# A change to a kernel

A Trainium2 kernel in raw Bass. Each change is traced through the code before it is run; then its result is given, and at the end why.

## The kernel

This version passes the check below. Parts that the changes do not touch are left out, as marked.

~~~python
from contextlib import ExitStack
import concourse.bass as bass
from concourse import mybir
P = 128
HALF = 512
NH = 8
HD = 32
DI = NH * HD
NS = 32
TAPS = 3
NEG = -1.0e30
EPS = 1e-5
# ... lines 13 to 18 left out
def hybrid_kernel(nc, x, ln_w, ln_b, in_w, conv_w, conv_b, A_log, D, dt_bias, rms_w, out_w,
# ... lines 20 to 22 left out
    NC = L // P
    NT = B * NC
    E, HF, _ = w1.shape
    RH = HH // 2
    CB = 2 * NS
# ... lines 28 to 31 left out
    with ctx:
# ... lines 33 to 36 left out
        psum = ctx.enter_context(nc.psum_tensor("psum", [P, 8 * HALF], F32))
        bank = [psum[:, i * HALF:(i + 1) * HALF] for i in range(8)]
        def psum_pair(i, width):
            return psum[:, i * HALF:i * HALF + width]
        ident = sb("ident", [P, P])
# ... lines 42 to 82 left out
        with scan:
# ... lines 84 to 88 left out
            G = NT
# ... lines 90 to 115 left out
            BC = sb1("BC", [NS, 2, 2, L])
            zs = sb1("zs", [P, NC, DI])
            thz = sb1("thz", [P, 2 * DI])
# ... lines 119 to 132 left out
            tok = sb1("tok", [P, 4, DI + NS])
            Ldec = sb1("Ldec", [P, 2, NH, P])
            edec = sb1("edec", [NS, 2, NC * NH])
            totals = sb1("totals", [NS, NC * NH])
            ones_col = sb1("ones_col", [P, 1])
            xdt = sb1("xdt", [P, 2, DI])
# ... lines 139 to 142 left out
            Xd = sb1("Xd", [P, 2, DI])
            S = sb1("S", [NS, 2, DI])
            faded = sb1("faded", [NS, DI])
            y1 = sb1("y1", [P, 4, DI])
            ysq = sb1("ysq", [P, DI])
# ... lines 148 to 157 left out
            out_nat = acc[:, 1, 0:DI]
            names = """x_in stx_ready mvx_ready vx_ready rstd_ready xt_ready tb_ready xn_ready proj_ready pad_copied
                zproj_ready z_tanh zs_ready dtproj_ready dtabs_ready dte_ready dtln_ready dA_ready acs_ready nacs_ready eacs_ready
                conv_done tap_scaled tap_added th_made th_ready xs_ready thc_made thc_ready bcs_ready bc_ready resid_T resid_ready
                tok_ready tok_copied seg_ready decay_ready gl_ready xd_ready xdt_ready st_ready state_ready y_ready y_drained
                to_end_ready shift_ready yg_ready ssq_ready ms_ready rs_ready b6_ready yT_copied t_ready t_drained mv_ready ve_ready rs2_ready lnx_ready
                xnT_copied dve_step pool_step pad_zero s_faded edec_ready sums_apart chooser""".split()
            s = {n: scan_sems.enter_context(nc.semaphore(n)) for n in names}
            def need(engine, name, count):
                if count > 0:
                    engine.wait_ge(s[name], count)
            T9 = TAPS * TAPS
            FIRST = 2 - 2 * NC
            LAST = G + 7
            def front(step):
                return step // NC + 1, step // NC + 2, step % NC
            def has(n):
                return 0 <= n < B
            with nc.Block() as block:
                @block.sync
                def _(sp):
# ... lines 179 to 204 left out
                    sp.wait_ge(s["y_ready"], (B - 1) * NC)
# ... lines 206 to 208 left out
                def _(pool):
                    g_ = nc.gpsimd
                    g_.memset(ident[:, :], 1.0).then_inc(s["pool_step"], 1)
# ... lines 212 to 220 left out
                    for m in (ident, ident_bf):
# ... lines 222 to 237 left out
                    def deviation(n):
                        pool.wait_ge(s["mvx_ready"], 2 * (n + 1))
                        need(pool, "xt_ready", 2 * n)
                        g_.tensor_tensor(rstd[:, :], mvx[:, :, 1], epst[:, 0:1].to_broadcast([P, NC]), ALU.add).then_inc(s["vx_ready"], 1)
# ... lines 242 to 247 left out
                    def fade(g):
# ... lines 249 to 251 left out
                        pool.wait_ge(s["state_ready"], g)
                        g_.tensor_tensor(faded[:, :].rearrange("p (h d) -> p h d", d=HD),
                                         S[:, g % 2, :].rearrange("p (h d) -> p h d", d=HD),
                                         edec[:, (g // NC) % 2, g % NC * NH:(g % NC + 1) * NH].unsqueeze(2).to_broadcast([NS, NH, HD]), ALU.mult).then_inc(s["s_faded"], 1)
                    def add_taps(n, taps):
                        for tap in taps:
# ... lines 258 to 260 left out
                            if tap == 1:
                                need(pool, "bcs_ready", n)
                                g_.tensor_tensor(accC[:, :], tapC[:, 0, :], tapC[:, 1, :], ALU.add).then_inc(s["tap_added"], 2)
                            else:
                                pool.wait_ge(s["tap_added"], n * T9 + tap)
                                g_.tensor_tensor(accC[:, :], accC[:, :], tapC[:, tap % 3, :], ALU.add).then_inc(s["tap_added"], 1)
                    def silu_x(n, m):
                        pool.wait_ge(s["th_ready"], 2 * n + m + 1)
                        need(pool, "y_ready", (n - 1) * NC)
# ... lines 270 to 280 left out
                    def chunk_in(g):
                        n, c = g // NC, g % NC
                        pool.wait_ge(s["tok_copied"], g + 1)
                        need(pool, "y_ready", g - 1)
                        need(pool, "xd_ready", g - 1)
                        xs3 = tok[:, g % 4, 0:DI].rearrange("p (h d) -> p h d", d=HD)
# ... lines 287 to 289 left out
                    def chunk_end(g):
                        pool.wait_ge(s["to_end_ready"], g + 1)
                        pool.wait_ge(s["xdt_ready"], g + 1)
                        need(pool, "st_ready", g - 1)
                        g_.tensor_tensor(Xd[:, g % 2, :].rearrange("p (h d) -> p h d", d=HD),
# ... lines 295 to 301 left out
                    def chunk_rs(g):
                        pool.wait_ge(s["ssq_ready"], g + 1)
                        need(pool, "t_drained", g - 3)
                        g_.tensor_tensor(rs[:, g % 4:g % 4 + 1], ssq[:, g % 4:g % 4 + 1], epst[:, :], ALU.add).then_inc(s["ms_ready"], 1)
                        pool.wait_ge(s["ms_ready"], g + 1)
                        g_.tensor_tensor(rs[:, g % 4:g % 4 + 1], rs[:, g % 4:g % 4 + 1], mhalf[:, :], ALU.pow).then_inc(s["rs_ready"], 1)
                    def chunk_rs2(g):
                        pool.wait_ge(s["mv_ready"], g + 1)
                        need(pool, "lnx_ready", g - 3)
                        g_.tensor_tensor(rs2[:, g % 4:g % 4 + 1], mv[:, g % 4, 1:2], epst[:, :], ALU.add).then_inc(s["ve_ready"], 1)
# ... lines 312 to 314 left out
                    for step in range(FIRST, LAST):
                        n, nn, j = front(step)
                        if 0 <= step - 3 < G:
                            chunk_rs(step - 3)
                        if 0 <= step - 1 < G:
                            chunk_end(step - 1)
                        if 0 <= step < G:
                            chunk_in(step)
                        if 0 <= step - 2 < G:
                            chunk_gate(step - 2)
                        if 0 <= step - 1 < G:
                            fade(step - 1)
                        if 0 <= step - 4 < G:
                            chunk_rs2(step - 4)
                        if has(n):
# ... lines 330 to 337 left out
                        if has(nn) and j == 5:
                            deviation(nn)
                @block.tensor
                def _(pe):
# ... lines 342 to 344 left out
                    for j in range(5):
# ... lines 346 to 348 left out
                        t.transpose(bank[j % 2][:, 0:n], in_nat[0:n, j, :], ident[0:n, 0:n]).then_inc(setup_T, 1)
                    for j in range(2):
                        pe.wait_ge(setup_copied, 4 + j)
                        t.transpose(bank[(5 + j) % 2][:, 0:P], out_nat[:, j * P:(j + 1) * P], ident[:, :]).then_inc(setup_T, 1)
# ... lines 353 to 359 left out
                    def turn_back(n, hf):
                        spare_free("xn_ready", 2 * n + hf + 1)
                        pe.wait_ge(s["xt_ready"], 2 * n + hf + 1)
                        for j in range(4):
                            last = t.transpose(spare[:, j * P:(j + 1) * P], xt[:, 4 * hf + j, :], ident[:, :])
                        last.then_inc(s["tb_ready"], 1)
                    def residual(n, hf):
                        spare_free("resid_ready", 2 * n + hf + 1)
                        pe.wait_ge(s["x_in"], 16 * (n + 1))
                        for j in range(4):
                            c = 4 * hf + j
                            last = t.transpose(spare[:, j * P:(j + 1) * P], x_in_sb[:, c * P:(c + 1) * P], ident[:, :])
                        last.then_inc(s["resid_T"], 1)
                    def project(n, u):
# ... lines 374 to 377 left out
                        t.matmul(spare[0:w, :], inT[:, DI + m * P:DI + m * P + w], xn[:, n % 2, hf * HALF:(hf + 1) * HALF],
                                 start=True, stop=True).then_inc(s["proj_ready"], 1)
                    def project_dt(n):
                        need(pe, "state_ready", states[0])
                        need(pe, "nacs_ready", n)
                        pe.wait_ge(s["xn_ready"], 2 * (n + 1))
                        for c in range(NC):
                            last = t.matmul(bank[5][:, DI + c * NH:DI + (c + 1) * NH], xn[:, n % 2, c * P:(c + 1) * P], inT[:, 576:584],
                                            start=True, stop=True)
                        last.then_inc(s["dtproj_ready"], 1)
                    def cumulate(n):
                        need(pe, "state_ready", states[0])
                        pe.wait_ge(s["dA_ready"], n + 1)
                        t.matmul(bank[5][:, DI:DI + NC * NH], upto[:, :], dA[:, n % 2, 0:NC * NH], start=True, stop=True)
                        t.matmul(bank[5][0:NS, DI + NC * NH:DI + 2 * NC * NH], ones_col[:, 0:1].to_broadcast([P, NS]), dA[:, n % 2, 0:NC * NH],
                                 start=True, stop=True)
                        t.matmul(bank[5][:, 384:512], dA[:, n % 2, :], upto[:, :], start=True, stop=True).then_inc(s["acs_ready"], 1)
                    def project_z(n, u):
                        spare_free("zs_ready", 4 * n + u + 1)
                        pe.wait_ge(s["xn_ready"], 2 * (n + 1))
                        for k in range(2):
                            c = 2 * u + k
                            last = t.matmul(spare[:, k * DI:(k + 1) * DI], xn[:, n % 2, c * P:(c + 1) * P], inT[:, 0:DI],
# ... lines 401 to 403 left out
                    def chunk_in(g):
                        n, c = g // NC, g % NC
                        sl = slice(c * P, (c + 1) * P)
                        pb = bank[g % 2]
                        if c == 0:
                            pe.wait_ge(s["xs_ready"], 2 * (n + 1))
                            pe.wait_ge(s["bc_ready"], 4 * (n + 1))
                        need(pe, "gl_ready", g - 1)
                        for m in range(2):
                            t.transpose(pb[:, m * P:(m + 1) * P], xsC[:, n % 2, m, sl], ident[:, :])
                        t.transpose(pb[:, DI:DI + NS], BC[:, n % 2, 0, sl], ident[0:NS, 0:NS])
                        t.matmul(pb[:, 384:512], BC[:, n % 2, 0, sl], BC[:, n % 2, 1, sl], start=True, stop=True).then_inc(s["tok_ready"], 1)
                    def chunk_seg(g):
                        n, c = g // NC, g % NC
                        if c == 0:
                            pe.wait_ge(s["sums_apart"], n + 1)
                        need(pe, "decay_ready", g)
                        for j in range(2):
                            seg = bank[2 + j][:, :].rearrange("p (h q) -> p h q", q=P)
                            t.matmul(seg, ident_bf[:, :], mask_after[:, :].unsqueeze(1).to_broadcast([P, 4, P]), start=True, stop=False)
                            t.matmul(seg, halves[:, n % 2, :], minus_one[:, c, 4 * j:4 * j + 4].unsqueeze(2).to_broadcast([P, 4, P]),
                                     start=False, stop=False)
                            last = t.matmul(seg, group_ones[:, 2 * c + j:2 * c + j + 1].to_broadcast([P, P]), apart[:, n % 2, :, :], start=False, stop=True)
                        last.then_inc(s["seg_ready"], 1)
                    def chunk_turn(step):
                        need(pe, "yT_copied", min(step - 3, G))
                        need(pe, "xnT_copied", min(step - 6, G))
                        need(pe, "t_drained", min(step - 3, G))
                        if 0 <= step - 3 < G:
                            g = step - 3
                            pe.wait_ge(s["yg_ready"], g + 1)
                            for j in range(2):
                                last = t.transpose(bank[6][:, j * P:(j + 1) * P], y1[:, g % 4, j * P:(j + 1) * P], ident[:, :])
                        if 0 <= step - 6 < G:
                            g = step - 6
                            pe.wait_ge(s["lnx_ready"], g + 1)
                            last = t.transpose(bank[6][:, 256:384], xnt[:, g % 2, :], ident[:, :])
                        last.then_inc(s["b6_ready"], 1)
                    def chunk_out(g):
                        pe.wait_ge(s["yT_copied"], g + 1)
                        need(pe, "xnT_copied", g - 2)
                        for j in range(2):
                            last = t.matmul(bank[6][:, 384:512], yT[:, g % 2, j, :], outT[:, j, :], start=(j == 0), stop=(j == 1))
                        last.then_inc(s["t_ready"], 1)
                    def chunk_y(g):
                        n, c = g // NC, g % NC
                        sl = slice(c * P, (c + 1) * P)
                        pe.wait_ge(s["xd_ready"], g + 1)
                        need(pe, "state_ready", g)
# ... lines 453 to 460 stand in the diff
                        for h in range(NH):
                            if h % 4 == 0:
                                m = h // 4
                                t.matmul(bank[4][:, DI + m * P:DI + (m + 1) * P], xsC[:, n % 2, m, sl], skip_w[:, m, :], start=True, stop=False)
                            last = t.matmul(bank[4][:, DI + h * HD:DI + (h + 1) * HD], Ldec[:, g % 2, h, :],
                                            xdt[:, g % 2, h * HD:(h + 1) * HD], start=False, stop=(h % 4 == 3))
                        if c:
                            last = t.matmul(bank[4][:, 0:DI], BC[:, n % 2, 1, sl], S[:, g % 2, :], start=True, stop=True)
                        last.then_inc(s["y_ready"], 1)
                    small_drained = [None, 0]
                    for step in range(FIRST, LAST):
                        n, nn, j = front(step)
                        if 0 <= step < G:
                            chunk_in(step)
                        if 3 <= step < G + 6:
                            chunk_turn(step)
                        if 0 <= step < G:
                            chunk_seg(step)
                        if has(n):
                            if j == 0:
                                project(n, 2)
                            if j == 1:
                                project(n, 4)
                            if j == 4:
                                project_z(n, 0)
                            if j == 5:
                                project_z(n, 1)
                        if has(n - 1) and j == 3:
                            project_z(n - 1, 2)
                        if has(nn):
                            if j == 2:
                                residual(nn, 0)
                            if j == 6:
                                turn_back(nn, 0)
                            if j == 7:
                                project(nn, 0)
                        if 0 <= step - 3 < G:
                            chunk_out(step - 3)
                        small = None
                        if has(n):
                            if j == 0:
                                project_dt(n)
                                small = ("dtabs_ready", n + 1)
                            if j == 3:
                                cumulate(n)
                                small = ("nacs_ready", n + 1)
                        if 0 <= step - 1 < G:
                            chunk_y(step - 1)
                        if small:
                            small_drained[:] = small
                        if has(n):
# ... lines 512 to 515 left out
                        if has(n - 1) and j == 3:
                            project_z(n - 1, 3)
                        if has(nn):
                            if j == 2:
                                residual(nn, 1)
                            if j == 6:
                                turn_back(nn, 1)
                            if j == 7:
                                project(nn, 1)
                @block.scalar
                def _(act):
                    a_ = nc.scalar
                    act.wait_ge(consts_in, 16 * N_CONST)
                    a_.activation(aexp[:, :], alog[:, :], ACT.Exp).then_inc(a_exp, 1)
# ... lines 530 to 533 left out
                    def turned_back(n, hf):
                        act.wait_ge(s["tb_ready"], 2 * n + hf + 1)
                        need(act, "zproj_ready", 4 * (n - 1))
                        a_.activation(xn[:, n % 2, hf * HALF:(hf + 1) * HALF], spare, ACT.Identity, scale=lnw[:, 0:1], bias=lnb[:, 0:1]
                                      ).then_inc(s["xn_ready"], 1)
                    def normalise(n, hf):
                        act.wait_ge(s["shift_ready"], n + 1)
                        need(act, "tb_ready", 2 * (n - 1) + hf + 1)
                        for c in range(4 * hf, 4 * hf + 4):
                            last = a_.activation(xt[:, c, :], t_all[:, n * NC + c, :], ACT.Identity, scale=rstd[:, c:c + 1],
                                                 bias=shift[:, c:c + 1])
                        last.then_inc(s["xt_ready"], 1)
                    def residual(n, hf):
                        act.wait_ge(s["resid_T"], 2 * n + hf + 1)
                        a_.activation(t_all[:, n * NC + 4 * hf:n * NC + 4 * hf + 4, :].rearrange("p a q -> p (a q)"), spare, ACT.Copy
                                      ).then_inc(s["resid_ready"], 1)
                    def pad_copy(n, u):
                        m, hf = u // 2, u % 2
                        act.wait_ge(s["proj_ready"], 6 * n + u + 1)
                        if m < 2:
                            if hf == 0:
                                need(act, "conv_done", 2 * (n - 1) + m + 1)
                            a_.activation(pad[:, m, 0:(HH + 2) * PITCH].rearrange("p (h w) -> p h w", w=PITCH)
                                          [:, 1 + hf * RH:1 + (hf + 1) * RH, 1:1 + WW],
                                          spare.rearrange("p (h w) -> p h w", w=WW), ACT.Copy).then_inc(s["pad_copied"], 1)
                        else:
# ... lines 560 to 563 left out
                            a_.activation(padC3[(1 - hf) * CB:(2 - hf) * CB, (RH + 1) * hf:(RH + 1) * hf + 1, 1:1 + WW],
                                          rows_[:, edge:edge + 1, :], ACT.Copy)
                            a_.activation(padC3[hf * CB:(hf + 1) * CB, 1:1 + RH, 1:1 + WW], rows_, ACT.Copy
                                          ).then_inc(s["pad_copied"], 1)
                    def weigh(n, taps):
                        for tap in taps:
                            r, c0 = tap // TAPS, tap % TAPS
                            win = padC[:, r * PITCH + c0:r * PITCH + c0 + WINC]
                            if tap == 0:
                                act.wait_ge(s["pad_copied"], 6 * (n + 1))
                                need(act, "tap_added", n * T9)
                                a_.activation(tapC[:, 0, :], win, ACT.Identity, scale=cw[:, 2, 0:1], bias=cb[:, 2:3]
                                              ).then_inc(s["tap_scaled"], 1)
                            else:
                                need(act, "tap_added", n * T9 + max(tap - 2, 0))
                                a_.activation(tapC[:, tap % 3, :], win, ACT.Copy, scale=cw[:, 2, tap:tap + 1]
                                              ).then_inc(s["tap_scaled"], 1)
                    def tanh_x(n, m):
                        act.wait_ge(s["conv_done"], 2 * n + m + 1)
                        need(act, "xs_ready", 2 * n + m)
                        a_.activation(th[:, :].rearrange("p (h w) -> p h w", w=WW),
                                      acc[:, m, :].rearrange("p (h w) -> p h w", w=PITCH)[:, :, 0:WW], ACT.Tanh
                                      ).then_inc(s["th_made"], 1)
                        act.wait_ge(s["th_made"], 2 * n + m + 1)
                        a_.activation(th[:, :], th[:, :], ACT.Identity, bias=1.0).then_inc(s["th_ready"], 1)
                    def tanh_bc(n):
                        act.wait_ge(s["tap_added"], T9 * (n + 1))
                        need(act, "bcs_ready", n)
                        a_.activation(thC[:, :].rearrange("p (h w) -> p h w", w=WW),
                                      accC[:, :].rearrange("p (h w) -> p h w", w=PITCH)[:, :, 0:WW], ACT.Tanh
                                      ).then_inc(s["thc_made"], 1)
                        act.wait_ge(s["thc_made"], n + 1)
                        a_.activation(thC[:, :], thC[:, :], ACT.Identity, bias=1.0).then_inc(s["thc_ready"], 1)
                    def spread_bc(n):
                        act.wait_ge(s["bcs_ready"], n + 1)
                        need(act, "y_ready", (n - 1) * NC)
                        for half in range(2):
                            for k in range(2):
                                a_.activation(BC[:, n % 2, k, half * HALF:(half + 1) * HALF],
                                              bcs[half * CB + k * NS:half * CB + (k + 1) * NS, :], ACT.Copy).then_inc(s["bc_ready"], 1)
                    def soft_plus(n):
                        act.wait_ge(s["dtabs_ready"], n + 1)
                        a_.activation(dte[:, :], dta[:, :], ACT.Exp, scale=-1.0).then_inc(s["dte_ready"], 1)
                        act.wait_ge(s["dte_ready"], n + 1)
                        need(act, "dA_ready", n)
                        a_.activation(dtl[:, :], dte[:, :], ACT.Ln, bias=1.0).then_inc(s["dtln_ready"], 1)
                    def decay_in(n):
                        act.wait_ge(s["nacs_ready"], n + 1)
                        need(act, "y_drained", (n - 1) * NC)
                        a_.activation(eAcs[:, n % 2, :], nAcs[:, n % 2, :], ACT.Exp, scale=-1.0).then_inc(s["eacs_ready"], 1)
                        need(act, "s_faded", (n - 1) * (NC - 1))
                        a_.activation(edec[:, n % 2, :], totals[:, :], ACT.Exp).then_inc(s["edec_ready"], 1)
                    def tanh_z(n, u):
                        act.wait_ge(s["zproj_ready"], 4 * n + u + 1)
                        need(act, "zs_ready", 4 * n + u)
                        a_.activation(thz[:, :], spare, ACT.Tanh).then_inc(s["z_tanh"], 1)
                    def chunk_in(g):
                        act.wait_ge(s["tok_ready"], g + 1)
                        need(act, "st_ready", g - 3)
                        need(act, "xdt_ready", g - 3)
                        a_.activation(tok[:, g % 4, :], bank[g % 2][:, 0:DI + NS], ACT.Copy).then_inc(s["tok_copied"], 1)
                    def chunk_decay(g):
                        n, c = g // NC, g % NC
                        act.wait_ge(s["seg_ready"], g + 1)
                        need(act, "y_ready", g - 1)
                        for j in range(2):
# ... lines 630 to 635 stand in the diff
                        need(act, "ssq_ready", g)
                        a_.activation(ysq[:, :], y1[:, g % 4, :], ACT.Square, scale=DI ** -0.5, accum_out=ssq[:, g % 4:g % 4 + 1]
                                      ).then_inc(s["ssq_ready"], 1)
                    def chunk_out(step):
                        act.wait_ge(s["b6_ready"], step - 2)
                        if 0 <= step - 3 < G:
                            g = step - 3
                            need(act, "t_ready", g - 1)
                            a_.activation(yT[:, g % 2, :, :], bank[6][:, 0:256].rearrange("p (j q) -> p j q", q=P), ACT.Copy
                                          ).then_inc(s["yT_copied"], 1)
                        if 0 <= step - 6 < G:
                            g = step - 6
                            a_.activation(xT_all[:, g, :], bank[6][:, 256:384], ACT.Copy).then_inc(s["xnT_copied"], 1)
                    WEIGH = {2: range(0, 3), 3: range(3, 6), 4: range(6, 9)}
                    for step in range(FIRST, LAST):
# ... lines 651 to 656 stand in the diff
                            chunk_decay(step)
                        if has(n):
                            if j == 0:
                                pad_copy(n, 2)
                            if j == 1:
                                pad_copy(n, 4)
                            if j == 4:
                                tanh_z(n, 0)
                            if j == 5:
                                tanh_z(n, 1)
                        if has(n - 1) and j == 3:
                            tanh_z(n - 1, 2)
                        if has(nn):
                            if j == 2:
                                residual(nn, 0)
                            if j == 6:
                                normalise(nn, 0)
                                normalise(nn, 1)
                                turned_back(nn, 0)
                        if has(n):
                            if j == 1:
                                soft_plus(n)
                            if j == 4:
                                decay_in(n)
                            if j in WEIGH:
                                weigh(n, WEIGH[j])
                            if j == 4:
                                tanh_x(n, 0)
                            if j == 5:
                                tanh_bc(n)
                            if j == 6:
                                tanh_x(n, 1)
                            if j == 7:
                                spread_bc(n)
                        if has(nn) and j == 7:
                            pad_copy(nn, 0)
                        if 0 <= step - 2 < G:
                            chunk_sq(step - 2)
                        if has(n):
                            if j == 0:
                                pad_copy(n, 3)
                            if j == 1:
                                pad_copy(n, 5)
                        if has(n - 1) and j == 3:
                            tanh_z(n - 1, 3)
                        if has(nn):
                            if j == 2:
                                residual(nn, 1)
                            if j == 6:
                                turned_back(nn, 1)
                            if j == 7:
                                pad_copy(nn, 1)
                @block.vector
                def _(dve):
# ... lines 711 to 728 left out
                    link(v.tensor_reduce(of_four[:, :], ident[:, :].rearrange("p (c h) -> p h c", h=4), AX, ALU.add))
                    link(v.tensor_reduce(of_group[:, :], ident[:, :].rearrange("p (c h) -> p c h", h=4), AX, ALU.add))
                    link(v.tensor_tensor(group_ones[:, :], of_group[:, 0:2 * NC], of_group[:, 2 * NC:4 * NC], ALU.add))
# ... lines 732 to 735 left out
                    for m in range(2):
                        link(v.tensor_tensor(skip_w[:, m, :].rearrange("p (h d) -> p h d", d=HD), ident[:, :].rearrange("p (h d) -> p h d", d=HD),
# ... lines 738 to 754 left out
                    def step_sizes(n):
                        dve.wait_ge(s["dtproj_ready"], n + 1)
                        need(dve, "dte_ready", n)
                        link(v.tensor_tensor(dtr[:, :].rearrange("p (c h) -> p c h", h=NH),
                                             bank[5][:, DI:DI + NC * NH].rearrange("p (c h) -> p c h", h=NH),
                                             dtb[:, :].unsqueeze(1).to_broadcast([P, NC, NH]), ALU.add))
                        v.scalar_tensor_tensor(dta[:, :], dtr[:, :], -1.0, dtr[:, :], ALU.mult, ALU.max
                                               ).then_inc(s["dtabs_ready"], 1)
                    def decays(n):
                        dve.wait_ge(s["dtln_ready"], n + 1)
                        need(dve, "xdt_ready", (n - 1) * NC)
                        link(v.scalar_tensor_tensor(dt[:, n % 2, :], dtr[:, :], 0.0, dtl[:, :], ALU.max, ALU.add))
                        need(dve, "acs_ready", n - 1)
                        v.tensor_tensor(dA[:, n % 2, :].rearrange("p (k c h) -> p k c h", c=NC, h=NH),
                                        dt[:, n % 2, :].rearrange("p (c h) -> p c h", h=NH).unsqueeze(1).to_broadcast([P, 2, NC, NH]),
                                        aneg[:, :].unsqueeze(1).unsqueeze(1).to_broadcast([P, 2, NC, NH]), ALU.mult
                                        ).then_inc(s["dA_ready"], 1)
                    def cumulated(n):
                        dve.wait_ge(s["acs_ready"], n + 1)
                        need(dve, "decay_ready", (n - 1) * NC)
                        need(dve, "eacs_ready", n - 1)
                        need(dve, "seg_ready", (n - 1) * NC)
                        link(v.tensor_copy(halves[:, n % 2, :], bank[5][:, 384:512]))
                        v.tensor_tensor(halves[64:P, n % 2, :], bank[5][64:P, 384:512], halves[64:P, n % 2, :].bitcast(F32), ALU.subtract)
                        need(dve, "edec_ready", n)
                        v.tensor_copy(totals[:, :], bank[5][0:NS, DI + NC * NH:DI + 2 * NC * NH])
                        v.tensor_scalar(nAcs[:, n % 2, :], bank[5][:, DI:DI + NC * NH], -1.0, None, ALU.mult).then_inc(s["nacs_ready"], 1)
                    def sums_apart(n):
                        dve.wait_ge(s["nacs_ready"], n + 1)
                        need(dve, "seg_ready", (n - 1) * NC)
                        v.tensor_tensor(apart[:, n % 2, :, :], halves[:, n % 2, :].bitcast(F32).unsqueeze(1).to_broadcast([P, 4, P]),
                                        of_four[:, :].unsqueeze(2).to_broadcast([P, 4, P]), ALU.mult).then_inc(s["sums_apart"], 1)
                    def gate_z(n, u):
                        dve.wait_ge(s["z_tanh"], 4 * n + u + 1)
                        need(dve, "yg_ready", (n - 1) * NC + 2 * u + 2)
                        v.scalar_tensor_tensor(zs[:, 2 * u:2 * u + 2, :].rearrange("p a d -> p (a d)"), thz[:, :], 1.0, spare,
                                               ALU.add, ALU.mult).then_inc(s["zs_ready"], 1)
                    def conv(n, m, taps):
                        dst = acc[:, m, :]
                        for tap in taps:
                            r, c0 = tap // TAPS, tap % TAPS
                            win = pad[:, m, r * PITCH + c0:r * PITCH + c0 + WIN]
                            if tap == 0:
                                dve.wait_ge(s["pad_copied"], 6 * n + 2 * m + 2)
                                need(dve, "xs_ready", 2 * (n - 1) + m + 1)
                                ins = v.tensor_scalar(dst, win, cw[:, m, 0:1], cb[:, m:m + 1], ALU.mult, ALU.add)
                            else:
                                ins = v.scalar_tensor_tensor(dst, win, cw[:, m, tap:tap + 1], dst, ALU.mult, ALU.add)
                            if tap < T9 - 1:
                                link(ins)
                            else:
                                ins.then_inc(s["conv_done"], 1)
                    def chunk_in(g):
                        dve.wait_ge(s["decay_ready"], g + 1)
                        dve.wait_ge(s["tok_ready"], g + 1)
                        need(dve, "xd_ready", g - 3)
                        v.tensor_copy(to_end[:, g % 4, :], Ldec[:, g % 2, :, P - 1]).then_inc(s["to_end_ready"], 1)
                        dve.wait_ge(s["to_end_ready"], g + 1)
                        v.tensor_tensor(Ldec[:, g % 2, :, :], Ldec[:, g % 2, :, :],
                                        bank[g % 2][:, 384:512].unsqueeze(1).to_broadcast([P, NH, P]), ALU.mult
# ... lines 815 to 827 stand in the diff
                            link(v.tensor_tensor(y1[:, g % 4, :].rearrange("p (h d) -> p h d", d=HD),
                                                 bank[4][:, 0:DI].rearrange("p (h d) -> p h d", d=HD),
# ... lines 830 to 837 stand in the diff
                        dve.wait_ge(s["rs_ready"], g + 1)
                        if c % 4 == 0:
                            dve.wait_ge(s["resid_ready"], 2 * n + c // 4 + 1)
                        v.scalar_tensor_tensor(t_all[:, g, :], bank[6][:, 384:512], rs[:, g % 4:g % 4 + 1], t_all[:, g, :], ALU.mult, ALU.add
                                               ).then_inc(s["t_drained"], 1)
                        dve.wait_ge(s["t_drained"], g + 1)
                        link(v.bn_stats(st6[:, :], t_all[:, g, :]))
                        need(dve, "rs2_ready", g - 3)
                        v.bn_aggr(mv[:, g % 4, :], st6[:, :]).then_inc(s["mv_ready"], 1)
                    def chunk_lnx(g):
                        dve.wait_ge(s["rs2_ready"], g + 1)
                        if g == 0:
                            dve.wait_ge(s["pad_zero"], 3)
                        need(dve, "b6_ready", g + 2)
                        v.tensor_scalar(xnt[:, g % 2, 1:P], t_all[:, g, 1:P], mv[:, g % 4, 0:1], rs2[:, g % 4:g % 4 + 1], ALU.subtract, ALU.mult
                                        ).then_inc(s["lnx_ready"], 1)
                    TAPS_AT = {0: ((0, range(0, 4)),), 1: ((0, range(4, 8)),), 2: ((0, range(8, 9)), (1, range(0, 3))),
                               3: ((1, range(3, 5)),), 4: ((1, range(5, 7)),), 5: ((1, range(7, 9)),)}
                    for step in range(FIRST, LAST):
                        n, nn, j = front(step)
                        if 0 <= step - 4 < G:
                            chunk_t(step - 4)
                        if 0 <= step - 2 < G:
                            chunk_y(step - 2)
                        if has(n - 1) and j == 4:
                            gate_z(n - 1, 3)
                        if has(n):
                            if j == 1:
                                step_sizes(n)
                            if j == 4:
                                cumulated(n)
                        if has(n):
                            if j in TAPS_AT:
                                for m, taps in TAPS_AT[j]:
                                    conv(n, m, taps)
                            if j == 2:
                                decays(n)
                        if 0 <= step < G:
                            chunk_in(step)
                        if 0 <= step - 5 < G:
                            chunk_lnx(step - 5)
                        if has(n) and j == 6:
                            sums_apart(n)
                        if has(n - 1) and j == 3:
                            gate_z(n - 1, 2)
                        if has(n):
                            if j == 4:
                                gate_z(n, 0)
                            if j == 5:
                                gate_z(n, 1)
                        if has(nn):
                            if j == 4:
                                statistics(nn, 0)
                            if j == 5:
                                statistics(nn, 1)
        with ExitStack() as attn:
# ... lines 894 to 1031 left out
            with nc.Block() as block:
# ... lines 1033 to 1069 left out
                def _(pool):
# ... lines 1071 to 1077 left out
                    def deviations(b):
# ... lines 1079 to 1081 left out
                        g_.tensor_tensor(rsb[:, :], mvb[:, :, 1], epst2[:, 0:1].to_broadcast([P, NC]), ALU.add).then_inc(r["veb_ready"], 1)
# ... lines 1083 to 1125 left out
                def _(pe):
# ... lines 1127 to 1132 left out
                    for h in range(NH):
                        if h >= 2:
                            pe.wait_ge(a["w_copied"], h - 1)
                        t.transpose(bank[h % 2][:, 0:P], wu[:, h * P:(h + 1) * P], ident[:, :]).then_inc(a["w_filled"], 1)
# ... lines 1137 to 1144 left out
                    t.transpose(bank[0][:, 0:E], router_nat[:, :], ident[0:E, 0:E]).then_inc(r["routerT_ready"], 1)
# ... lines 1146 to 1156 left out
                    def tokens(b, half):
                        to = side_bank(a["xtok_ready"], 2 * b + half + 1)
                        for j in range(NH1):
                            last = t.transpose(to[:, j * P:(j + 1) * P], xT_all[:, b * NC + half * NH1 + j, :], ident[:, :])
# ... lines 1161 to 1207 left out
                    def turn_rows(b, half):
                        to = side_bank(r["x2s_ready"], 2 * b + half + 1)
                        pe.wait_ge(r["x2_ready"], b * NC + (half + 1) * NH1)
                        for j in range(NH1):
                            last = t.transpose(to[:, j * P:(j + 1) * P], rows[:, 0, half * NH1 + j, 0:P], ident[:, :])
# ... lines 1213 to 1231 left out
                    def turn_weights(e, k):
                        to = side_bank(r["wT_split"], 2 * e + k + 1) if k < 2 else side_bank(r["wT_high"], 3 * e + 3)
                        pe.wait_ge(r["wn_in"], 80 * (e + 1))
                        for f, (f0, n) in enumerate(FCH):
                            if k < 2:
                                last = t.transpose(to[:, f0:f0 + n], (w1n, w3n)[k][0:n, f, :], ident[0:n, 0:n])
                            else:
                                last = t.transpose(to[0:n, f * P:(f + 1) * P], w2n[:, f0:f0 + n], ident[:, :])
# ... lines 1240 to 1266 left out
                def _(act):
# ... lines 1268 to 1277 left out
                    def copy_u(g, half):
                        act.wait_ge(a["attended"], g * NP + (NP if half else NH1))
                        need2(act, "out_ready", 4 * (g - 1) + 2 * half + 2)
                        s_.activation(u_sb[:, half, :], bank[4 + half][:, :], ACT.Copy).then_inc(a["u_copied"], 1)
                    def high_query(g, half):
# ... lines 1283 to 1285 left out
                        s_.activation(qT[:, g % 2, 0, cols], SIDE["queries", g, half][:, :], ACT.Copy).then_inc(a["q_high"], 1)
                    def copy_rows(b, half):
# ... lines 1288 to 1290 left out
                        s_.activation(x2s[:, half, :, :], SIDE["rows", b, half].rearrange("p (j q) -> p j q", q=P), ACT.Copy
                                      ).then_inc(r["x2s_ready"], 1)
                    def second_copy(b):
# ... lines 1294 to 1296 left out
                        s_.activation(rows[:, 1, :, 0:P], rows[:, 0, :, 0:P], ACT.Copy).then_inc(r["second_rows"], 1)
# ... lines 1298 to 1300 left out
                    def high_weights(e, k):
# ... lines 1302 to 1307 left out
                        if k < 2:
                            s_.activation(wT[:, 2 * k * HF:(2 * k + 1) * HF], source[:, 0:HF], ACT.Copy).then_inc(r["wT_high"], 1)
                        else:
                            low_ = 4 * HF
                            s_.activation(wT[:, low_:low_ + (NF - 1) * P].bitcast(F32), source[:, 0:(NF - 1) * P], ACT.Copy)
                            s_.activation(wT[0:LASTF, low_ + (NF - 1) * P:low_ + NF * P].bitcast(F32),
                                          source[0:LASTF, (NF - 1) * P:NF * P], ACT.Copy).then_inc(r["wT_high"], 1)
                    def high_tokens(b, half):
                        act.wait_ge(a["xtok_filled"], 2 * b + half + 1)
                        need2(act, "attended", (b - 1) * NH * NP)
                        s_.activation(x_tok[:, b % 2, 0, half * NH1:(half + 1) * NH1, :],
                                      SIDE["tokens", b, half].rearrange("p (k q) -> p k q", q=P), ACT.Copy).then_inc(a["xtok_high"], 1)
# ... lines 1320 to 1345 left out
                def _(dve):
# ... lines 1347 to 1367 left out
                    v.tensor_scalar(vu_w[:, :, P:P + 1], ident[:, 0:1].unsqueeze(1).to_broadcast([P, NH, 1]), -1.0, None, ALU.mult)
# ... lines 1369 to 1394 left out
                    def find_peak(g, m_):
# ... lines 1396 to 1403 left out
                        if diag:
                            need2(dve, "peak_found", g * NP + m_)
                            v.tensor_tensor_reduce(out=masked[:, 0:n], in0=bank[3][:, 0:n], in1=ahead_wide[:, HALF - n:HALF], scale=1.0,
                                                   scalar=NEG, op0=ALU.add, op1=ALU.max, accum_out=to).then_inc(a["peak_found"], 1)
# ... lines 1408 to 1412 left out
                    def mask_diag(T):
                        dve.wait_ge(a["scores_ready"], T + 1)
                        v.tensor_tensor(bank[T % RS][:, 0:P], bank[T % RS][:, 0:P], mask_after[:, :], ALU.add).then_inc(a["diag_masked"], 1)
# ... lines 1416 to 1421 left out
                    def add_output(g, half, pair):
# ... lines 1423 to 1429 left out
                        for j in range(2):
# ... lines 1431 to 1433 left out
                            last = v.scalar_tensor_tensor(tile, source[:, j, 0:P], rinv[:, n % 2, j:j + 1], tile, ALU.mult, ALU.add)
# ... lines 1435 to 1488 left out
                    def shares(b):
                        dve.wait_ge(r["expo_ready"], b + 1)
                        step(v.tensor_reduce(den[:, :], expo[:, :, :], AX, ALU.add))
                        step(v.reciprocal(den[:, :], den[:, :]))
                        step(v.tensor_tensor(probs[:, :, :], expo[:, :, :], wide(den[:, :]), ALU.mult))
                    def without_first(b):
                        step(v.scalar_tensor_tensor(probs[:, :, :], first[:, :, :], -2.0, probs[:, :, :], ALU.mult, ALU.add))
                    def chosen_two(b):
                        if b:
                            dve.wait_ge(r["rank_ready"], b)
                        v.tensor_tensor(both[:, :].rearrange("p (c e) -> p c e", e=E), first[:, :, :], second[:, :, :], ALU.add
                                        ).then_inc(r["both_ready"], 1)
                    def gates(b):
                        step(v.tensor_tensor(den[:, :], best[:, :], best2[:, :], ALU.add))
                        step(v.tensor_scalar(den[:, :], den[:, :], 1e-9, None, ALU.add))
# ... lines 1504 to 1506 left out
                    def ranks(b):
                        dve.wait_ge(r["rank_ready"], b + 1)
                        dve.wait_ge(r["both_ready"], b + 1)
                        v.tensor_tensor(spot[:, :, :], SIDE["rank", b][:, 0:NC * E].rearrange("p (c e) -> p c e", e=E), regions, ALU.add
                                        ).then_inc(r["rank_drained"], 1)
                    def slots(b):
# ... lines 1513 to 1515 left out
                        step(v.tensor_reduce(slot_f[:, :], picked[:, :, :, :].rearrange("p k c e -> p (k c) e"), AX, ALU.add))
                    def counts(b):
                        v.tensor_copy(slot[:, :, :].rearrange("p k c -> p (k c)"), slot_f[:, :]).then_inc(r["slots_ready"], 1)
                        step(v.tensor_reduce(fresh[:, :], both[:, :].rearrange("p (c e) -> p e c", e=E), AX, ALU.add))
                        v.tensor_tensor(before[:, 1 - b % 2, :], before[:, b % 2, :], fresh[:, :], ALU.add).then_inc(r["before_ready"], 1)
# ... lines 1521 to 1592 left out
                    step(v.tensor_reduce(ngroups[:, :], full[:, :, :], AX, ALU.add))
                    step(v.tensor_copy(upto_e[:, :], ngroups[:, :]))
                    for e in range(1, E):
                        step(v.tensor_tensor(upto_e[:, e:e + 1], upto_e[:, e:e + 1], upto_e[:, e - 1:e], ALU.add))
                    step(v.tensor_scalar(skip[:, :], ngroups[:, :], -float(GS), float(NTOK), ALU.mult, ALU.add))
# ... lines 1598 to 1600 left out
                    step(v.tensor_reduce(row_f[:, :], leap[:, :, :], AX, ALU.add))
                    step(v.scalar_tensor_tensor(row_f[:, :], groups_f, float(GS), row_f[:, :], ALU.mult, ALU.add))
                    step(v.tensor_reduce(exp_f[:, :], passed[:, :, :], AX, ALU.add))
# ... lines 1604 to 1607 left out
        with ExitStack() as moe:
# ... lines 1609 to 1624 left out
            with nc.Block() as block:
# ... lines 1626 to 1660 left out
                def _(pe):
# ... lines 1662 to 1666 left out
                    def turn(g):
# ... lines 1668 to 1670 left out
                        for j in range(4):
                            last = t.transpose(bank[6 + g % 2][:, j * P:(j + 1) * P], xg[:, g % NX, j, 0:P], ident[:, :])
# ... lines 1673 to 1711 left out
                def _(act):
                    a_ = nc.scalar
                    def high(g):
# ... lines 1715 to 1717 left out
                        a_.activation(xhi[:, g % 2, :], bank[6 + g % 2][:, :], ACT.Copy).then_inc(m["x_high"], 1)
                    def silu(g, f):
# ... lines 1720 to 1724 left out
                        a_.activation(act1[0:n, u % 2, :], bank[u % 2][0:n, :], ACT.Silu).then_inc(m["silu_ready"], 1)
# ... lines 1726 to 1765 left out
        with ExitStack() as fin:
# ... lines 1767 to 1772 left out
            with nc.Block() as block:
# ... lines 1774 to 1785 left out
                def _(pe):
                    for b in range(B):
                        pe.wait_ge(f["summed"], b + 1)
                        for hf in range(2):
                            if b >= 2:
                                pe.wait_ge(f["drained_vector"] if hf else f["drained_scalar"], b - 1)
                            for j in range(4):
                                last = nc.tensor.transpose(bank[2 * (b % 2) + hf][:, j * P:(j + 1) * P], t_all[:, b * NC + 4 * hf + j, :], ident[:, :])
                            last.then_inc(f["turned"], 1)
                @block.scalar
                def _(act):
                    for b in range(B):
# ... lines 1798 to 1800 left out
                        nc.scalar.activation(o_st[:, b % 2, 0:HALF], bank[2 * (b % 2)][:, :], ACT.Copy).then_inc(f["drained_scalar"], 1)
# ... lines 1802 to 1805 left out
                def _(dve):
                    v = nc.vector
                    def add(b):
                        tiles = t_all[:, b * NC:(b + 1) * NC, :]
                        dve.wait_ge(y_in[b % NY], 16 * (b // NY + 1))
                        v.tensor_tensor(tiles, tiles, y2[:, b % NY, :, 0:P], ALU.add).then_inc(f["summed_one"], 1)
                        dve.wait_ge(f["summed_one"], b + 1)
                        v.tensor_tensor(tiles, tiles, y2[:, b % NY, :, P:2 * P], ALU.add).then_inc(f["summed"], 1)
# ... lines 1814 to 1818 left out
                    for b in range(B):
                        add(b)
# ... lines 1821 to 1842 left out
~~~

## The check

Each version is built for the chip and then run in the instruction-level simulator with its race detector on. The run must end, and the outputs must be finite and agree with the reference within bounds. A version can fail by a data race, a semaphore race, a deadlock, NaN or inf, wrong values, a read of memory that it has not written, or a refusal by the build. The simulator fills memory that was never written with NaN and refuses most reads of bytes that still belong to an earlier tile.

## Change 1, to the kernel above

~~~diff
--- before.py
+++ after.py
@@ -453,8 +453,11 @@
                         if small_drained[0]:
                             pe.wait_ge(s[small_drained[0]], small_drained[1])
                         states[0] = g + 1
-                        t.matmul(bank[5][0:NS, 0:DI], tok[:, g % 4, DI:DI + NS], Xd[:, g % 2, :], start=True, stop=True
-                                 ).then_inc(s["st_ready"], 1)
+                        last = t.matmul(bank[5][0:NS, 0:DI], tok[:, g % 4, DI:DI + NS], Xd[:, g % 2, :], start=True, stop=(c == 0))
+                        if c:
+                            pe.wait_ge(s["s_faded"], g - g // NC)
+                            last = t.matmul(bank[5][0:NS, 0:DI], ident[0:NS, 0:NS], faded[:, :], start=False, stop=True)
+                        last.then_inc(s["st_ready"], 1)
                         need(pe, "y_drained", g)
                         pe.wait_ge(s["gl_ready"], g + 1)
                         pe.wait_ge(s["xdt_ready"], g + 1)
@@ -630,6 +633,11 @@
                             last = a_.activation(Ldec[:, g % 2, 4 * j:4 * j + 4, :],
                                                  bank[2 + j][:, :].rearrange("p (h q) -> p h q", q=P), ACT.Exp)
                         last.then_inc(s["decay_ready"], 1)
+                    def state(g):
+                        act.wait_ge(s["st_ready"], g + 1)
+                        need(act, "y_ready", g)
+                        need(act, "s_faded", g - g // NC)
+                        a_.activation(S[:, (g + 1) % 2, :], bank[5][0:NS, 0:DI], ACT.Copy).then_inc(s["state_ready"], 1)
                     def chunk_sq(g):
                         act.wait_ge(s["yg_ready"], g + 1)
                         need(act, "ms_ready", g - 3)
@@ -651,6 +659,8 @@
                         n, nn, j = front(step)
                         if 0 <= step < G:
                             chunk_in(step)
+                        if 0 <= step - 2 < G:
+                            state(step - 2)
                         if 3 <= step < G + 6:
                             chunk_out(step)
                         if 0 <= step < G:
@@ -815,13 +825,11 @@
                                         ).then_inc(s["gl_ready"], 1)
                     def chunk_y(g):
                         n, c = g // NC, g % NC
-                        dve.wait_ge(s["st_ready"], g + 1)
                         dve.wait_ge(s["y_ready"], g + 1)
                         need(dve, "b6_ready", g - 3)
                         need(dve, "ssq_ready", g - 3)
                         if c == 0:
                             v.tensor_copy(y1[:, g % 4, :], bank[4][:, DI:2 * DI]).then_inc(s["y_drained"], 1)
-                            v.tensor_copy(S[:, (g + 1) % 2, :], bank[5][0:NS, 0:DI]).then_inc(s["state_ready"], 1)
                         else:
                             if c == 1:
                                 dve.wait_ge(s["eacs_ready"], n + 1)
@@ -830,8 +838,6 @@
                                                  eAcs[:, n % 2, c * NH:(c + 1) * NH].unsqueeze(2).to_broadcast([P, NH, HD]), ALU.mult))
                             v.tensor_tensor(y1[:, g % 4, :], y1[:, g % 4, :], bank[4][:, DI:2 * DI], ALU.add
                                             ).then_inc(s["y_drained"], 1)
-                            dve.wait_ge(s["s_faded"], g - g // NC)
-                            v.tensor_tensor(S[:, (g + 1) % 2, :], faded[:, :], bank[5][0:NS, 0:DI], ALU.add).then_inc(s["state_ready"], 1)
                     def chunk_t(g):
                         n, c = g // NC, g % NC
                         dve.wait_ge(s["t_ready"], g + 1)
~~~

### Trace

1. Diff, in order.
 - PE `chunk_y`: the bank 5 `[0:NS, 0:DI]` product gets `stop=(c == 0)`. For c>0 a wait on `s_faded` and a second matmul `ident[0:NS, 0:NS]` by `faded` follow. `st_ready` moves to the last of the two.
 - ACT gains `state(g)`, which waits on `st_ready`, `y_ready` and `s_faded`, copies bank 5 to `S[:, (g + 1) % 2, :]` and increments `state_ready`.
 - The ACT loop calls `state(step - 2)` after `chunk_in(step)`.
 - DVE `chunk_y` loses its `st_ready` wait, both S writes and the `s_faded` wait.

2. Does the second matmul add correctly? `ident[0:NS,0:NS].T @ faded` is [32,256] in bank 5 columns 0..255, the same output as the first. The first has `start=True`, and no other PE instruction lies between, so the has-written bits for these columns are set and the second accumulates. Its operands are SBUF and its output is PSUM. Both contractions yield NS rows, so shapes agree. Closed.

3. Is the `s_faded` value right? The threshold `g - g // NC`, with fades only for c>0, gives (NC=8, as the j values suggest) g=1: 1; g=7: 7; g=9: 8; g=15: 14. That equals the number of fades through g, and the removed DVE wait used the same value. In `state`, g=0 gives 0 and g=8 gives 7, the fades of chunks 1 to 7. Closed by the arithmetic.

4. Can `faded` be overwritten while PE reads it? `fade(g)` has `pool.wait_ge(s["state_ready"], g)`. That count needs `state(g-1)`, which waits on `st_ready` g, incremented by the matmul that read `faded` for g-1. Closed.

5. Can S be overwritten early? `state(g)` writes slot (g+1)%2, read before by PE `chunk_y(g-1)` and `fade(g-1)`. `need(act, "y_ready", g)` covers the first and the `s_faded` need the second. PE `chunk_y(g)` reads slot g%2 only after `state_ready` g. For g=0 there is no earlier reader, and slot 1 is written before chunk 1 uses it. For the last chunk, G-1, the call falls at step G+1, below LAST=G+7. Closed.

6. Can PE overwrite bank 5 before ACT has copied it? `chunk_y(g+1)` needs `state_ready` g+1, and `project_dt` and `cumulate` need `states[0]`, the last chunk's count. Closed for PE writers.

7. Is there a cycle? PE step g+1 runs `chunk_y(g)`, now waiting on `fade(g)` at Pool step g+1. Ahead of it there, `chunk_in(g+1)` needs `tok_copied` g+2, from the first item of ACT step g+1, fed by the first item of PE step g+1. `chunk_gate(g-1)` has its waits left out. The DVE result it would use, `y_drained` g, comes from `y_ready` g at PE step g. `fade(g)` needs `state(g-1)` at ACT step g+1, whose `st_ready` g comes from PE step g. On ACT, `state(step-2)` stands before `chunk_out`, which PE awaits through `yT_copied`; its inputs come from PE step-1 and Pool step-1. For g=0 the `s_faded` wait is skipped; for g=1, PE step 2 waits on Pool step 2, which waits on `state(0)` at ACT step 2. All edges point backwards in step order on the printed lines.

8. What did removing DVE's S write change for bank 5? Formerly DVE did all three drains of that bank in queue order: the state, `step_sizes` and `cumulated`. Now ACT reads columns 0..255 on partitions 0..31, while `step_sizes` reads columns DI onward on all partitions. Both touch bank 5, quadrant 0. Question: does a wait separate them?

9. Take step 8, j=0, G>8, with n=2 in range (B at least 3; otherwise the same occurs at step 0's successors for n=1 where chunk 0 exists). PE runs `project_dt(2)`, giving `dtproj_ready` 3, and then `chunk_y(7)`, giving `st_ready` 8 and later `y_ready` 8. `small_drained` is assigned after this `chunk_y`, so `chunk_y(7)` does not wait on `dtabs_ready` 3.
 - ACT step 9: `chunk_in(9)`, then `state(7)`, which waits on `st_ready` 8, `y_ready` 7 and `s_faded` 7.
 - DVE step 9: `chunk_t(5)`, `chunk_y(7)` with `y_ready` 8, then `step_sizes(2)` with `dtproj_ready` 3 and `dte_ready` 2.
 None of DVE's waits needs `state_ready` 8, and none of `state(7)`'s waits needs `dtabs_ready` 3. The next `chunk_y(8)` on PE needs both, but that is after the two reads. So the reads are unordered.

10. Does an earlier ACT or DVE signal order them anyway? `y_ready` 8 follows `st_ready` 8 on PE, which says when ACT may start, not that it has finished. ACT must first finish `chunk_in(9)`, which can place the copy beside the DVE read. DVE `chunk_in(9)`, which waits on `decay_ready` 10 from ACT after `state(7)`, comes later in the DVE loop than `step_sizes`. The suspicion stands.

11. The same holds at j=4 and already with small n. For n=1: step 3 (j=3) has `cumulate(1)` then `chunk_y(2)` on PE. At step 4, ACT runs `state(2)` and DVE runs `chunk_y(2)` then `cumulated(1)`, which copies `bank[5][:, 384:512]`, `bank[5][0:NS, ...]` and the dt columns. `cumulated` waits on `acs_ready`, `decay_ready`, `eacs_ready`, `seg_ready` and `edec_ready`, for n=1 mostly at zero. None implies `state_ready` 3. In this n=1 case `decay_ready` and `seg_ready` thresholds are 0.

12. Is read against read a fault? The Trainium skill (PSUM) says two engines on one bank and quadrant at once raise a collision, with ScalarE read against VectorE read included and disjoint columns no help; readers mostly get wrong data. Elsewhere the kernel separates such reads: DVE `chunk_in` waits on `decay_ready` after ACT's copy from `bank[g % 2]`, and `chunk_turn` waits on `t_drained` for bank 6. Bank 5 has lost that separation.

13. Weighing: accumulation, counts, S and `faded` hazards, and step order close. The one open fault is the unordered ACT and DVE reads of bank 5, quadrant 0, at `step_sizes` and `cumulated`. The forecast is a PSUM bank conflict; the doubt is whether the detector counts two reads that a schedule may keep apart in time.

Verdict before the run: it fails with a data race (chance of passing: 27 in 100).

### Result

The version failed with a data race.

~~~text
PsumBankConflict: PSUM bank conflict (core 0): Activation READ(psum) and the earlier DVE READ(psum) both use PSUM bank 5, partitions 0-31, and nothing orders them: the earlier instruction is DVE instruction #115 and engine Activation is only synchronized with DVE instructions through #108.
Prior Instruction I-7634 : DVE TensorCopy wait:S[acs_ready]>=2 out=[dt.float32r@halves_set+128:[[256, 128], [1, 128]]] in=[dt.float32@psum_set+2944:[[4096, 128], [1, 128]]]  update:S[dve_step]++1
Current Instruction I-5548 : ACT Activation wait:S[s_faded]>=2 out=[dt.float32@S_set+256:[[512, 32], [1, 256]]] in=[dt.float32@psum_set+2560:[[4096, 32], [1, 256]], 0, 1, 0] func=ActivationFunctionType.Copy  update:S[state_ready]++1
~~~

## Trying a fix

Step 11 found this: the ACT read, `s_faded`>=2 into `S_set+256`, is `state(2)`; the DVE read, `acs_ready`>=2 into `halves_set+128`, is `cumulated(1)`. Bank 5 needs `state_ready` 3 waited there, and step 9's `step_sizes` needs `(n - 1) * NC`.

~~~diff
--- before.py
+++ after.py
@@ -765,4 +765,5 @@
                     def step_sizes(n):
                         dve.wait_ge(s["dtproj_ready"], n + 1)
+                        need(dve, "state_ready", (n - 1) * NC)
                         need(dve, "dte_ready", n)
                         link(v.tensor_tensor(dtr[:, :].rearrange("p (c h) -> p c h", h=NH),
@@ -782,4 +783,5 @@
                     def cumulated(n):
                         dve.wait_ge(s["acs_ready"], n + 1)
+                        need(dve, "state_ready", (n - 1) * NC + 3)
                         need(dve, "decay_ready", (n - 1) * NC)
                         need(dve, "eacs_ready", n - 1)
~~~

Both DVE reads now follow the ACT copy of the latest chunk. The next copy already follows them, because PE waits on `dtabs_ready` or `nacs_ready` before its next state product. The new risk is deadlock: each awaited `state` stands near the start of the same ACT step, before `soft_plus` and `decay_in`, and its printed inputs come from earlier DVE steps. Left-out waits keep some doubt. Chance of passing: 88 in 100.

The patched version passed the check.

The pass confirms that `cumulated` now follows the ACT copy; it does not test the `step_sizes` wait alone, and the patched version was not run on a chip. The value of `B` is not printed, and with `B` below 3 the `step_sizes` wait is always skipped. The patch cures the fault: both DVE functions really wait on `state_ready`, and ACT still does the state copy. It gives up the overlap of `step_sizes` and `cumulated` with that copy. A wait in `state` on `nacs_ready` or `dtabs_ready` could order the same reads the other way round.

## Why change 1 failed

The message's rule decides: two engines' reads of one bank and quadrant need an order between them, even over disjoint columns. The Trainium skill (PSUM) agrees: simultaneous ScalarE and VectorE reads raise a collision and mostly return wrong data. A chip would be harmed whenever they overlap (not run). Before the change both reads stood in DVE's own queue, which kept them apart.

The trace in hindsight. Step 11 found the reported pair exactly; step 8 named the lost queue order and step 12 the rule.

Step 9 is false in "otherwise the same occurs at step 0's successors for n=1": `project_dt(1)` runs at step 0, with no `chunk_y(-1)`, and `chunk_y(0)` then waits for `dtabs_ready` 2, so `state(0)` follows `step_sizes(1)`.

Step 7 is false in "All edges point backwards in step order": `chunk_y(g)` at PE step g+1 waits on `fade(g)` at Pool step g+1, the same step. It also leaned on the left-out waits of `chunk_gate`.

The result settles the doubt of step 13: the checker does count two unordered reads. The patched version also guards the `step_sizes` pair of step 9, for n of 2 and up.

To carry over. When a change moves an access of a PSUM bank from one engine to another, list every other engine's reads and writes of that bank and quadrant, disjoint columns included, and find the semaphore waits that replace the lost queue order.
